# A change to a kernel

A Trainium2 kernel in raw Bass. Each change is traced through the code before it is run; then its result is given, and at the end why.

## The inputs

From the reference program:

~~~python
kernel_name = 'mk_adj_ffn_d1_adj_256_90e4c5'
~~~

The reference program's inputs, by name, type and shape:

~~~text
x: float32 [4096, 256]
adj: float32 [4096, 4096]
L0_gnn_W: float32 [256, 256]
L0_gnn_a: float32 [512]
L0_ffn_Wr: float32 [256, 8]
L0_ffn_br: float32 [8]
L0_ffn_ln_g: float32 [8, 256]
L0_ffn_ln_b: float32 [8, 256]
L0_ffn_W1: float32 [8, 256, 1024]
L0_ffn_b1: float32 [8, 1024]
L0_ffn_W2: float32 [8, 1024, 256]
L0_ffn_b2: float32 [8, 256]
~~~

## The kernel

This version passes the check below. Parts that the changes do not touch are left out, as marked.

~~~python
from contextlib import ExitStack
import concourse.bass as bass
from concourse import mybir
ALU = mybir.AluOpType
ACT = mybir.ActivationFunctionType
F32 = mybir.dt.float32
F16 = mybir.dt.float16
BF16 = mybir.dt.bfloat16
U32 = mybir.dt.uint32
I32 = mybir.dt.int32
P = 128
SLOPE = 0.2
LN_EPS = 1e-5
MASKED = 1.0e15
LOSCALE = 1024.0
DUMP = 256
PSCALE = 1024.0
def build(nc, x, adj, gnn_w, gnn_a, w_r, b_r, ln_g, ln_b, w1, b1, w2, b2, out):
    N, D = x.shape
    E = w_r.shape[1]
    HID = w1.shape[2]
    T = N // P
    KD = D // P
    HC = HID // P
    G = 4
    GJ = T // G
    GW = GJ * P
    HALF = N // 2
    S = 2
    R = S * P
    REGION = N + R
    ROW = D + 4
    RB = 4
    NBATCH = T // RB
    RING = 2 * RB
    XRING = 6
    CHUNKS = 4
    CW = KD * HID // 2
    GS = G - 1
    TS = GS * GJ
    XC = 8
    TC = T // XC
    NB = 2 * N // R
    FT = NB + E - 1
    NSEG = 2 * E
    XR = 4
    assert D == 256 and HID == 1024 and E == 8 and CW == 1024 and T % 4 == 0 and NB % XR == 0
    rows_dram = nc.dram_tensor("rows_dram", [E * REGION, ROW], F32, kind="Internal").ap()
    wsplit_dram = nc.dram_tensor("wsplit_dram", [E * CHUNKS, P, 2 * CW], F16, kind="Internal").ap()
# ... lines 50 to 54 left out
    with ExitStack() as ctx:
        def sb(name, shape, dt, stack=ctx):
            return stack.enter_context(nc.sbuf_tensor(name, shape, dt))
        def sem(name):
            return ctx.enter_context(nc.semaphore(name))
        def row_like(buffer, start, width):
            return buffer[:, start:start + width]
        tp = [ctx.enter_context(nc.psum_tensor(f"tp{u}", [P, GW], F32)) for u in range(2)]
        acc = [ctx.enter_context(nc.psum_tensor(f"acc{u}", [P, 2 * D], F32)) for u in range(2)]
        xt_ps = ctx.enter_context(nc.psum_tensor("xt_ps", [P, 512], F32))
        rt_ps = ctx.enter_context(nc.psum_tensor("rt_ps", [P, 512], F32))
# ... lines 66 to 84 left out
        wh32 = sb("wh32", [P, GJ, D], F32, front)
        pt_hi = [sb(f"pt_hi{g}", [P, GW], F16, front) for g in range(GS)]
        pt_lo = [sb(f"pt_lo{g}", [P, GW], F16, front) for g in range(GS)]
        pt32 = sb("pt32", [P, GW], F32, front)
        x_late = sb("x_late", [P, N], F32, front)
        wsp = [sb(f"wsp{q}", [P, 2 * CW], F16, front) for q in range(CHUNKS)]
        xnt_b = sb("xnt_b", [P, 2 * D], F32, front)
        xnt = [row_like(xnt_b, u * D, D) for u in range(2)]
# ... lines 93 to 201 left out
        s_t = sem("p_transposed")
        s_hi = sem("p_hi_done")
        s_lo = sem("p_lo_done")
        s_av = sem("av_done")
        s_x1 = sem("x1_step")
# ... lines 207 to 209 left out
        s_xlp = sem("xl_t_in_psum")
        s_xlt = sem("xl_t_in_sbuf")
        s_nb = sem("row_shift_done")
        s_g2 = sem("logit_scale_done")
# ... lines 214 to 225 left out
        s_wc = [sem(f"w_chunk_hi_loaded{q}") for q in range(CHUNKS)]
        s_wsp = sem("w_chunk_split")
        s_wst = [sem(f"w_chunk_stored{q}") for q in range(CHUNKS)]
        s_tab = sem("table_done")
        s_tail_in = sem("tail_rows_done")
# ... lines 231 to 252 left out
        def chain(eng, sem_, base):
            n = [0]
            def link(ins):
                n[0] += 1
                ins.then_inc(sem_, 1)
                eng.wait_ge(sem_, base + n[0])
            return link, n
        X1 = 4
        TOP = 4
        def halves(t):
            return S if not isinstance(t, int) or t < NB else 1
        def total(t, each):
            return each * S * t if not isinstance(t, int) or t <= NB else each * (S * NB + t - NB)
        def after(o, k, more):
            return XR * o + k + more, (k + more) % XR, o + (k + more) // XR
        def tiles(eng, body):
            for t in range(XR):
                body(t // XR, t % XR)
            with eng.Fori(1, NB // XR - 1) as o:
                for k in range(XR):
                    body(o, k)
            for t in range(NB - XR, FT):
                body(t // XR, t % XR)
        def apart(eng):
            eng.sem_inc(s_apart, 1)
        def within(i, first, last):
            return not isinstance(i, int) or first <= i <= last
        TO = T // 2
        def chunks(chunk):
            for c in range(XC + 1):
                chunk(c, c * TC)
        def in_batch(b):
            return 0 <= b < NBATCH
        def x_tile(i):
            return x_early[:, i, :] if i < T // 2 else x_rest[:, i - T // 2, :]
        @block.sync
        def _(sp):
            for c in range(XC):
                dst = x_early if c < XC // 2 else x_rest
                at = (c % (XC // 2)) * TC
                sp.dma_start(dst[:, at:at + TC, :], x_view[:, c * TC:(c + 1) * TC, :]).then_inc(s_x[c], 16)
                if c == 0:
                    sp.dma_start(wcat[:, :, 0:D], gnn_w.rearrange("(k p) n -> p k n", p=P)).then_inc(s_par, 16)
                    sp.dma_start(a_rep[:, :, :],
                                 gnn_a.rearrange("(o k d) -> o k d", o=1, k=2).broadcast_to([P, 2, D])).then_inc(s_par, 16)
            def load_adj(i, h):
                sp.dma_start(adj_sb[:, h * HALF:(h + 1) * HALF], adj_tiles[i, :, h * HALF:(h + 1) * HALF]).then_inc(s_adj[h], 16)
            def load_w(e, q):
                src = w1_view[e, q] if q < 2 else w2_view[e, q - 2]
                dst = wf[q]
                if q >= 2:
                    dst = dst.rearrange("p (c d) -> p c d", d=D)
                sp.dma_start(dst, src).then_inc(s_wf[q], 16)
            def store_w(e, q):
                sp.wait_ge(s_wsp, CHUNKS * e + q + 1)
                sp.dma_start(wsplit_dram[CHUNKS * e + q], wsp[q][:, :]).then_inc(s_wst[q], 16)
            load_adj(0, 0)
            load_adj(0, 1)
            with nc.allow_non_contiguous_dma(reason="one column for each partition"):
                sp.dma_start(g_cols[:, :, :], ln_g.rearrange("e (k p) -> p e k", p=P)).then_inc(s_par2, 16)
                sp.dma_start(b_cols[:, :, :], ln_b.rearrange("e (k p) -> p e k", p=P)).then_inc(s_par2, 16)
                sp.dma_start(b1_cols[:, :, :], b1.rearrange("e (c p) -> p e c", p=P)).then_inc(s_par2, 16)
            sp.dma_start(w_r_sb[:, :, :], w_r.rearrange("(k p) e -> p k e", p=P)).then_inc(s_par2, 16)
            sp.dma_start(b_r_rep[:, :], b_r.rearrange("(o e) -> o e", o=1).broadcast_to([P, E])).then_inc(s_par2, 16)
            def store_x1(n):
                sp.wait_ge(s_x1, X1 * n + 3)
                sp.dma_start(out_view[:, n, :], x1[n % XRING][:, :]).then_inc(s_out, 16)
            def load_x1(n):
                if n >= XRING:
                    sp.wait_ge(s_row, n - XRING + 1)
                    sp.wait_ge(s_out, 16 * (n - XRING + 2))
                sp.dma_start(x1[n % XRING][:, :], x_view[:, n, :]).then_inc(s_xr[n % XRING], 16)
            def tile_step(i):
                e, q = i // CHUNKS, i % CHUNKS
                if i >= CHUNKS:
                    store_x1(i - CHUNKS)
                if i + 1 < T:
                    for h in range(2):
                        sp.wait_ge(s_mk[h], i + 1)
                        load_adj(i + 1, h)
                if e > 0:
                    store_w(e - 1, q)
                load_w(e, q)
                load_x1(i)
            sp.wait_ge(s_pc, 8)
            sp.dma_start(out[N:N + R, :].rearrange("(s p) d -> p s d", p=P),
                         zrow[:, 0:S * D].rearrange("p (s d) -> p s d", s=S)).then_inc(s_out, 16)
            sp.wait_ge(s_xnt_ps, T)
            for i in range(T):
                tile_step(i)
                if i == CHUNKS:
                    sp.dma_start(b2_rep[:, :], b2.rearrange("(o e) d -> o (e d)", o=1).broadcast_to([P, E * D])).then_inc(s_b2, 16)
            for q in range(CHUNKS):
                store_w(E - 1, q)
            def load_chunk(j):
                sp.dma_start(w_sb[:, j * 2 * CW:(j + 1) * 2 * CW], wsplit_dram[j]).then_inc(s_we[j // CHUNKS], 16)
            for h in range(2):
                sp.wait_ge(s_mk[h], T)
            for q in range(CHUNKS):
                sp.wait_ge(s_wst[q], 16 * E)
                load_chunk(q)
            sp.wait_ge(s_b, T)
            for q in range(CHUNKS):
                load_chunk(CHUNKS + q)
            for n in range(T - CHUNKS, T):
                store_x1(n)
            sp.wait_ge(s_tail_in, 1)
            for k in range(0, E, 2):
                row = sp.value_load(tail_row[0:1, k:k + 1], min_val=0, max_val=E * REGION - R)
                sp.dma_start(rows_dram[bass.ds(row, R), :].rearrange("(s p) d -> p s d", p=P),
                             zrow[:, :].rearrange("p (s d) -> p s d", s=S)).then_inc(s_tail, 16)
            sp.wait_ge(s_tail, 16 * E)
            for r in range(RING):
                sp.wait_ge(s_sc[r], 32 * T // RING)
            sp.wait_ge(s_av, G * T)
            sp.wait_ge(s_tab, 1)
            for r in range(XR):
                sp.wait_ge(s_xs[r], 16)
            for e in range(E):
                sp.wait_ge(s_we[e], 16 * CHUNKS)
                sp.sem_inc(s_wr, CHUNKS)
                if 0 < e < E - 1:
                    for q in range(CHUNKS):
                        load_chunk(CHUNKS * (e + 1) + q)
            sp.wait_ge(s_ysc, total(FT, 16))
        @block.gpsimd
        def _(pool):
# ... lines 380 to 408 left out
            def cast_w(e, q):
                if e > 0:
                    pool.wait_ge(s_wst[q], 16 * e)
                src = w1_view[e, q] if q < 2 else w2_view[e, q - 2]
                dst = wsp[q][:, 0:CW]
                if q >= 2:
                    dst = dst.rearrange("p (c d) -> p c d", d=D)
                pool.dma_start(dst, src).then_inc(s_wc[q], 16)
            def w_rest(e, q):
                pool.wait_ge(s_wf[q], 16 * e + 16)
                pool.wait_ge(s_wc[q], 16 * e + 16)
                pool.tensor_tensor(wf[q], wf[q], wsp[q][:, 0:CW], ALU.subtract).then_inc(s_wp, 1)
            def row_scales(b):
                m = mv[b % 2]
                r = rs[b % 2]
                pool.wait_ge(s_mv1, RB * b + RB)
                pool.tensor_scalar(va[:, 0:RB], m[:, :, 1], 1.0 + LN_EPS, LN_EPS * LN_EPS, ALU.mult, ALU.add).then_inc(s_ve, 1)
                pool.tensor_scalar(va[:, RB:2 * RB], m[:, :, 1], 1.0, LN_EPS, ALU.mult, ALU.add).then_inc(s_ve, 1)
                pool.wait_ge(s_ve, 2 * b + 2)
                pool.tensor_tensor(r[:, :], va[:, :], half_neg[:, 0:2 * RB], ALU.pow).then_inc(s_r1, 1)
                pool.wait_ge(s_r1, b + 1)
                pool.tensor_tensor(mr[:, :], m[:, :, 0], r[:, 0:RB], ALU.mult).then_inc(s_mr, 1)
                pool.tensor_tensor(gs[:, :], va[:, 0:RB], r[:, 0:RB], ALU.mult).then_inc(s_mr, 1)
                pool.wait_ge(s_mr, 2 * b + 1)
                pool.tensor_scalar(nb[b % 2][:, :], mr[:, :], -1.0, 0.0, ALU.mult, ALU.add).then_inc(s_nb, 1)
                pool.wait_ge(s_mr, 2 * b + 2)
                pool.tensor_tensor(g2[b % 2][:, :], gs[:, :], r[:, RB:2 * RB], ALU.mult).then_inc(s_g2, 1)
            def gates(b):
                at = RB * (b % 2)
                row = rows[:, at:at + RB, :]
                pool.wait_ge(s_ge, b + 1)
                pool.tensor_scalar(both[:, :], exp_gap[:, :], 1.0, 1.0, ALU.mult, ALU.add).then_inc(s_gt, 1)
                pool.tensor_copy(row[:, :, D], dest[:, RB * b:RB * b + RB]).then_inc(s_meta, 1)
                pool.wait_ge(s_gt, 4 * b + 1)
                pool.tensor_tensor(first[:, :], both[:, :], neg_one[:, :], ALU.pow).then_inc(s_gt, 1)
                pool.wait_ge(s_top2, TOP * b + 3)
                pool.tensor_scalar(row[:, :, D + 3], idxf[:, :, 0], 1.0, 1.0, ALU.mult, ALU.add).then_inc(s_meta, 1)
                pool.wait_ge(s_gt, 4 * b + 2)
                pool.tensor_tensor(row[:, :, D + 1], exp_gap[:, :], first[:, :], ALU.mult).then_inc(s_gt, 1)
                pool.wait_ge(s_gt, 4 * b + 3)
                pool.tensor_tensor(row[:, :, D + 2], first[:, :], row[:, :, D + 1], ALU.subtract).then_inc(s_gt, 1)
            def scatter_rows(b, k):
                pool.wait_ge(s_slot, b + 1)
                pool.wait_ge(s_meta, 2 * b + 2)
                pool.wait_ge(s_gt, 4 * b + 4)
                for c in range(2):
                    pool.indirect_dma_start(
                        out=rows_dram[:, :], out_offset=bass.IndirectOffsetOnAxis(ap=slot[b % 2][:, k, c:c + 1], axis=0),
                        in_=rows[:, RB * (b % 2) + k, :], in_offset=None).then_inc(s_sc[RB * (b % 2) + k], 16)
            def attend(i):
                b, q = i // RB - 2, i % RB
                if in_batch(b):
                    if q == 0:
                        gates(b)
                    scatter_rows(b, q)
                if q == 0 and in_batch(b + 1):
                    row_scales(b + 1)
                if i + 1 < T:
                    w_rest((i + 1) // CHUNKS, (i + 1) % CHUNKS)
                if i + 2 < T:
                    cast_w((i + 2) // CHUNKS, (i + 2) % CHUNKS)
            cast_w(0, 0)
            cast_w(0, 1)
            w_rest(0, 0)
            for i in range(T + RB):
                attend(i)
            gates(NBATCH - 1)
            for k in range(RB):
                scatter_rows(NBATCH - 1, k)
            for r in range(RING):
                pool.wait_ge(s_sc[r], 32 * T // RING)
            for q in range(CHUNKS):
                pool.wait_ge(s_wst[q], 16 * E)
            pool.wait_ge(s_av, G * T)
            pool.wait_ge(s_tab, 1)
            pool.iota(dump[:, :], [[P, S]], base=N, channel_multiplier=1,
                      allow_small_or_imprecise_dtypes=True).then_inc(s_du, 1)
            pool.wait_ge(s_du, 1)
            def index(t, r, o):
                e = pool.value_load(table_e[0:1, bass.ds(t, 1)], min_val=0, max_val=E - 1)
                pool.wait_ge(s_xs[r], 16 * o + 16)
                apart(pool)
                ns = halves(t)
                for s in range(ns):
                    pool.tensor_scalar(dz[:, s:s + 1], xs[r][:, s, D + 3:D + 4], 0.0, dump[:, s:s + 1], ALU.is_equal,
                                       ALU.mult).then_inc(s_dz, 1)
                pool.tensor_copy(expert[:, :], iota_e1[:, bass.ds(e, 1)]).then_inc(s_ex, 1)
                pool.wait_ge(s_dz, total(t + 1, 1))
                apart(pool)
                for s in range(ns):
                    pool.tensor_scalar(yidx[r][:, s:s + 1], xs[r][:, s, D:D + 1], 1.0, dz[:, s:s + 1], ALU.mult,
                                       ALU.add).then_inc(s_yi, 1)
                pool.wait_ge(s_ex, t + 1)
                apart(pool)
                for s in range(ns):
# ... lines 504 to 508 left out
            def scatter_y(t, r):
                pool.wait_ge(s_yi, total(t + 1, 1))
                pool.wait_ge(s_y, t + 1)
                if within(t, 1, FT):
                    pool.wait_ge(s_ysc, total(t, 16))
                apart(pool)
                for s in range(halves(t)):
                    pool.indirect_dma_start(
                        out=out[:, :], out_offset=bass.IndirectOffsetOnAxis(ap=yidx[r][:, s:s + 1], axis=0),
                        in_=y_sb[r % 2][:, s, :], in_offset=None, compute_op=ALU.add).then_inc(s_ysc, 16)
            def ffn(o, k):
                if within(XR * o + k, 0, FT - 3):
                    index(*after(o, k, 2))
                scatter_y(XR * o + k, k)
# ... lines 523 to 527 left out
        def _(pe):
            pe.wait_ge(s_pc, 8)
            def project_t(i, k4):
                u = k4 % 2
                pe.wait_ge(s_xn, i + 1)
                if within(i, 2, T):
                    pe.wait_ge(s_xnt, i - 1)
                for k in range(KD):
                    m = pe.transpose(tp[u][:, k * P:(k + 1) * P], xn4[k4][:, k * P:(k + 1) * P], ident[:, :])
                m.then_inc(s_xnt_ps, 1)
            def project(i, u):
                pe.wait_ge(s_xnt, i + 1)
                if within(i, 2, T):
                    pe.wait_ge(s_whl, i - 1)
                    pe.wait_ge(s_tr, 2 * i - 2)
                for k in range(KD):
                    pe.matmul(tp[u][:, 512:512 + D + 2], xnt[u][:, k * P:(k + 1) * P], wcat[:, k, :],
                              start=(k == 0), stop=(k == KD - 1))
                for k in range(KD):
                    m = pe.matmul(acc[u][:, 0:P], wa_rep[:, k, :], xnt[u][:, k * P:(k + 1) * P],
                                  start=(k == 0), stop=(k == KD - 1))
                m.then_inc(s_wh, 1)
            def first_steps(c, start):
                for k in range(min(TC, T + 2 - start)):
                    first_step(start + k, k)
            def first_step(i, k):
                u = k % 2
                if within(i, 0, T - 1):
                    project_t(i, k)
                if isinstance(i, int) and i == 1:
                    pe.wait_ge(s_wa, 1)
                if within(i, 1, T):
                    project(i - 1, 1 - u)
            chunks(first_steps)
            def p_transpose(i, u, g):
                if g % 2 == 0:
                    pe.wait_ge(s_e[g // 2], i + 1)
                if g == 1:
                    if within(i, 1, T):
                        pe.wait_ge(s_hi, G * i)
                elif g > 1 or within(i, 1, T):
                    pe.wait_ge(s_lo, GS * i + max(g - 1, 0))
                for c in range(GJ):
                    m = pe.transpose(tp[g % 2][:, c * P:(c + 1) * P], sc[u][:, (GJ * g + c) * P:(GJ * g + c + 1) * P], ident[:, :])
                m.then_inc(s_t, 1)
            def av(i, u, g):
                o = acc[u][:, 0:D]
                if g < GS:
                    pe.wait_ge(s_lo, GS * i + g + 1)
                else:
                    pe.wait_ge(s_hi, G * i + G)
                if g == 0 and within(i, 2, T):
                    pe.wait_ge(s_x1, X1 * (i - 2) + 3)
                for c in range(GJ):
                    j = GJ * g + c
                    cols = slice(c * P, (c + 1) * P)
                    if g < GS:
                        pe.matmul(o, pt_hi[g][:, cols], wh[:, j, 0, :], start=(j == 0), stop=False)
                        pe.matmul(o, pt_hi[g][:, cols], wh[:, j, 1, :], start=False, stop=False)
                        m = pe.matmul(o, pt_lo[g][:, cols], wh[:, j, 0, :], start=False, stop=False)
                    else:
                        m = pe.matmul(o, pt32[:, cols], wh32[:, c, :], start=False, stop=(c == GJ - 1))
                m.then_inc(s_av, 1)
            def router_t(b, h):
                pe.wait_ge(s_row, RB * b + 2 * h + 2)
                for j in range(2):
                    for k in range(KD):
                        m = pe.transpose(xt_ps[:, (j * KD + k) * P:(j * KD + k + 1) * P],
                                         rows[:, RB * (b % 2) + 2 * h + j, k * P:(k + 1) * P], ident[:, :])
                m.then_inc(s_xlp, 1)
            def router_mm(b, h):
                pe.wait_ge(s_xlt, 2 * b + h + 1)
                if b > 0:
                    pe.wait_ge(s_slot, b)
                for j in range(2):
                    o = rt_ps[:, (2 * h + j) * E:(2 * h + j + 1) * E]
                    for k in range(KD):
                        m = pe.matmul(o, xnt_b[:, (j * KD + k) * P:(j * KD + k + 1) * P], w_r_sb[:, k, :], start=(k == 0),
                                      stop=(k == KD - 1))
                m.then_inc(s_lg, 1)
            def router_pos(b):
                pe.wait_ge(s_oh, b + 1)
                for k in range(RB):
                    o = rt_ps[:, 64 + k * E:64 + (k + 1) * E]
                    pe.matmul(o, tri[:, :], oh[:, k, :], start=True, stop=(k == 0))
                    for j in range(k):
                        pe.matmul(o, ones[:, :], oh[:, j, :], start=False, stop=(j == k - 1))
                for k in range(RB):
                    m = pe.matmul(rt_ps[:, 64 + RB * E:64 + RB * E + E], ones[:, :], oh[:, k, :], start=(k == 0), stop=(k == RB - 1))
                m.then_inc(s_pos, 1)
            def attend(i):
                u, b, q = i % 2, i // RB - 1, i % RB
                now = i < T
                if now:
                    p_transpose(i, u, 0)
                    p_transpose(i, u, 1)
                if 1 <= i <= T:
                    av(i - 1, 1 - u, 3)
                if in_batch(b) and q in (1, 2):
                    router_t(b, q - 1)
                if now:
                    av(i, u, 0)
                if in_batch(b) and q in (1, 2):
                    router_mm(b, q - 1)
                if in_batch(b) and q == 3:
                    router_pos(b)
                if now:
                    p_transpose(i, u, 2)
                    av(i, u, 1)
                    p_transpose(i, u, 3)
                    av(i, u, 2)
            pe.wait_ge(s_whl, T)
            for i in range(T + RB):
                attend(i)
            def ffn_t(t, r, o):
                pe.wait_ge(s_xs[r], 16 * o + 16)
                if within(t, 1, FT):
                    pe.wait_ge(s_xg, t)
                ns = halves(t)
                for k in range(KD):
                    for s in range(ns):
                        m = pe.transpose(xt_ps[:, (k * ns + s) * P:(k * ns + s + 1) * P], xs[r][:, s, k * P:(k + 1) * P],
                                         ident[:, :])
                m.then_inc(s_xtp, 1)
            def expert_of(t):
                return pe.value_load(table_e[0:1, bass.ds(t, 1)], min_val=0, max_val=E - 1)
            def up(t):
                e = expert_of(t)
                pe.wait_ge(s_wr, e * CHUNKS + CHUNKS)
                pe.wait_ge(s_xh, t + 1)
                rt = halves(t) * P
                for c in range(HC):
                    if c % (HC // 2) == 0 and within(t, 1, FT):
                        pe.wait_ge(s_ge1, 2 * t - 1 + c // (HC // 2))
                    o = tp[c // 4][:, (c % 4) * rt:(c % 4 + 1) * rt]
                    for k in range(KD):
                        at = e * (CHUNKS * 2 * CW) + k * 2 * CW + c * P
                        w_hi = w_sb[:, bass.ds(at, P)]
                        w_lo = w_sb[:, bass.ds(at + CW, P)]
                        cols = slice(k * rt, (k + 1) * rt)
                        pe.matmul(o, w_hi, x_hi[:, cols], start=(k == 0), stop=False)
# ... lines 669 to 694 left out
            def ffn(o, k):
                t = XR * o + k
                if within(t, 0, FT - 2):
                    up(t + 1)
                if within(t, 0, FT - 3):
                    ffn_t(*after(o, k, 2))
                down(t, k % 2)
            tiles(pe, ffn)
        @block.scalar
        def _(act):
            def mask(n, u, h):
                act.wait_ge(s_adj[h], 16 * (n + 1))
                if within(n, 2, T):
                    act.wait_ge(s_b, n - 1)
                cols = slice(h * HALF, (h + 1) * HALF)
                act.activation(bias_sb[u][:, cols], adj_sb[:, cols], ACT.Relu, bias=big[:, 0:1], scale=-3.0e38).then_inc(s_mk[h], 1)
            def first_steps(c, start):
                if XC - 2 <= c < XC:
                    mask(0, 0, c - XC + 2)
                for k in range(min(TC, T + 2 - start)):
                    first_step(start + k, k % 2)
# ... lines 716 to 730 left out
            chunks(first_steps)
            def exps(n, u, h):
                if h == 0:
                    act.wait_ge(s_b, n + 1)
                cols = slice(h * HALF, (h + 1) * HALF)
                act.activation(sc[u][:, cols], sc[u][:, cols], ACT.Exp, bias=mn[u][:, 0:1], scale=-1.0,
                               accum_out=rsum[u][:, h:h + 1]).then_inc(s_e[h], 1)
            def p_hi(i, g):
                act.wait_ge(s_t, G * i + g + 1)
                if within(i, 1, T):
                    act.wait_ge(s_av, G * i + g - 3)
                dst = pt_hi[g] if g < GS else pt32
                act.activation(dst[:, :], tp[g % 2][:, :], ACT.Copy, scale=PSCALE).then_inc(s_hi, 1)
            def normalise(b, k):
                act.wait_ge(s_nb, b + 1)
                if b > 1:
                    act.wait_ge(s_sc[RB * (b % 2) + k], 32 * (b // 2))
                at = RB * (b % 2) + k
                act.activation(rows[:, at, 0:D], x1[(RB * b + k) % XRING][:, :], ACT.Identity, bias=nb[b % 2][:, k:k + 1],
                               scale=rs[b % 2][:, k:k + 1]).then_inc(s_row, 1)
            def gate_exp(b):
                act.wait_ge(s_top, b + 1)
                if b > 0:
                    act.wait_ge(s_gt, 4 * b)
                act.activation(exp_gap[:, :], gap_l[:, :], ACT.Exp).then_inc(s_ge, 1)
            def w_scaled(n):
                q = n % CHUNKS
                act.wait_ge(s_wp, n + 1)
                act.activation(wsp[q][:, CW:2 * CW], wf[q], ACT.Copy, scale=LOSCALE).then_inc(s_wsp, 1)
            def router(b, h):
                act.wait_ge(s_xlp, 2 * b + h + 1)
                if b + h > 0:
                    act.wait_ge(s_lg, 2 * b + h)
                act.activation(xnt_b[:, :], xt_ps[:, :], ACT.Copy).then_inc(s_xlt, 1)
            def attend(i):
                u, b, q = i % 2, i // RB - 1, i % RB
                now = i < T
                ahead = i + 2 < T
                if now:
                    p_hi(i, 0)
                    p_hi(i, 1)
                if ahead:
                    mask(i + 2, u, 0)
                if in_batch(b) and q in (1, 2):
                    router(b, q - 1)
                if in_batch(b) and q == 3:
                    gate_exp(b)
                if ahead:
                    mask(i + 2, u, 1)
                if now:
                    p_hi(i, 2)
                if i + 1 < T:
                    exps(i + 1, 1 - u, 0)
                if now:
                    p_hi(i, 3)
                if i + 1 < T:
                    exps(i + 1, 1 - u, 1)
                if now:
                    w_scaled(i)
                if in_batch(b) and q == 0:
                    for k in range(RB):
                        normalise(b, k)
            mask(1, 1, 0)
            mask(1, 1, 1)
            exps(0, 0, 0)
            exps(0, 0, 1)
            for i in range(T + RB):
                attend(i)
            act.wait_ge(s_tail_in, 1)
            for k in range(1, E, 2):
                row = act.value_load(tail_row[0:1, k:k + 1], min_val=0, max_val=E * REGION - R)
                act.dma_start(rows_dram[bass.ds(row, R), :].rearrange("(s p) d -> p s d", p=P),
                              zrow[:, :].rearrange("p (s d) -> p s d", s=S)).then_inc(s_tail, 16)
            def load_x(t, r, o):
                if within(t, XR, FT):
                    act.wait_ge(s_xtp, t - XR + 1)
                    act.wait_ge(s_wt, t - XR + 1)
                row = act.value_load(table_row[0:1, bass.ds(t, 1)], min_val=0, max_val=E * REGION - R)
                ns = halves(t)
                act.dma_start(xs[r][:, 0:ns, :],
                              rows_dram[bass.ds(row, ns * P), :].rearrange("(s p) d -> p s d", p=P)).then_inc(s_xs[r], 16)
            def expert_of(t):
                return act.value_load(table_e[0:1, bass.ds(t, 1)], min_val=0, max_val=E - 1)
            def scaled(t):
                e = expert_of(t)
                act.wait_ge(s_xtp, t + 1)
                if within(t, 1, FT):
                    act.wait_ge(s_xh, t)
                rt = halves(t) * P
                for k in range(KD):
                    ins = act.activation(xg[:, k * rt:(k + 1) * rt], xt_ps[:, k * rt:(k + 1) * rt], ACT.Identity,
                                         bias=b_cols[:, bass.ds(e, 1), k], scale=g_cols[:, bass.ds(e, 1), k])
                ins.then_inc(s_xg, 1)
            def gelu(t, half):
                e = expert_of(t)
                act.wait_ge(s_g1, 2 * t + 1 + half)
                if half == 0 and within(t, 1, FT):
                    act.wait_ge(s_hh, t)
                rt = halves(t) * P
                for c in range(half * HC // 2, (half + 1) * HC // 2):
                    ins = act.activation(hf[:, c * rt:(c + 1) * rt], tp[half][:, (c % 4) * rt:(c % 4 + 1) * rt], ACT.Gelu,
                                         bias=b1_cols[:, bass.ds(e, 1), c])
                ins.then_inc(s_ge1, 1)
# ... lines 834 to 836 left out
            for q in range(CHUNKS):
                act.wait_ge(s_wst[q], 16 * E)
            act.wait_ge(s_tail, 16 * E)
            act.wait_ge(s_av, G * T)
# ... lines 841 to 846 left out
            def ffn(o, k):
                t = XR * o + k
                if within(t, 0, FT - 2):
                    gelu(t + 1, 0)
                if within(t, 0, FT - 3):
                    scaled(t + 2)
                if within(t, 0, FT - 2):
                    gelu(t + 1, 1)
                if within(t, 0, FT - XR - 1):
                    load_x(*after(o, k, XR))
            tiles(act, ffn)
        @block.vector
        def _(dve):
            link, n = chain(dve, s_ds, 0)
            link(dve.memset(big[:, :], MASKED))
            def project_a():
                dve.wait_ge(s_par, 16 * 2)
                dve.wait_ge(s_pc, 8)
                for k in range(KD):
                    for h in range(2):
                        ins = dve.tensor_tensor_reduce(wjunk[k][:, h * D:(h + 1) * D], wcat[:, k, 0:D], a_rep[:, h, :], 1.0, 0.0,
                                                       ALU.mult, ALU.add, wcat[:, k, D + h:D + h + 1])
                link(ins)
                for k in range(KD):
                    ins = dve.tensor_scalar(wa_rep[:, k, :], ones[:, :], wcat[:, k, D + 1:D + 2], None, ALU.mult)
                ins.then_inc(s_wa, 1)
            def stats(i):
                dve.bn_stats(bst[:, i, :], x_tile(i)).then_inc(s_st, 1)
# ... lines 875 to 888 left out
            def normalise(i, k):
                if within(i, TC, T):
                    dve.wait_ge(s_xnt_ps, i - TC + 1)
                dve.tensor_scalar(xn4[k][:, :], x_tile(i), mean[:, i:i + 1], rstd[:, i:i + 1],
                                  ALU.subtract, ALU.mult).then_inc(s_xn, 1)
            def first_steps(c, start):
                more = c + 1 < XC
                for k in range(min(TC, T + 2 - start)):
                    if k == 0 and more:
                        moments(c + 1)
                    if k == 2 and more:
                        dve.wait_ge(s_rstd, c + 2)
                        dve.wait_ge(s_mean, c + 2)
# ... lines 902 to 907 left out
            def first_step(i, k):
                if within(i, 0, T - 3):
                    normalise(i + 2, (k + 2) % TC)
                if within(i, 2, T + 1):
                    n, u = i - 2, k % 2
                    dve.wait_ge(s_whh, n + 1)
                    ins = dve.tensor_copy(s_col[:, n:n + 1], tp[u][:, 512 + D:512 + D + 1])
                    if n < TS:
                        ins = dve.tensor_tensor(wh[:, n, 1, :], tp[u][:, 512:512 + D], wh[:, n, 0, :], ALU.subtract)
                    ins.then_inc(s_whl, 1)
# ... lines 918 to 937 left out
            def scores(n, u, h):
                if within(n, 2, T):
                    dve.wait_ge(s_t, G * (n - 2) + 2 * h + 2)
                cols = slice(h * HALF, (h + 1) * HALF)
                dve.scalar_tensor_tensor(out=sc[u][:, cols], in0=t_row[:, cols], scalar=s_col8[:, bass.ds(n, 1)],
                                         in1=t2_row[:, cols], op0=ALU.add, op1=ALU.min).then_inc(s_c, 1)
            def masked(n, u):
                dve.wait_ge(s_c, 2 * n + 2)
                dve.wait_ge(s_dg, n + 1)
                apart(dve)
                dve.tensor_tensor_reduce(sc[u][:, :], sc[u][:, :], bias_sb[u][:, :], 1.0, 3.0e38,
                                         ALU.add, ALU.min, mn[u][:, 0:1]).then_inc(s_b, 1)
            def diagonal(n, u):
                for h in range(2):
                    dve.wait_ge(s_mk[h], n + 1)
                diag = bias_sb[u][:, n * P:(n + 1) * P]
                dve.tensor_tensor(diag, diag, off_diag[:, :], ALU.mult).then_inc(s_dg, 1)
            def p_lo(i, g):
                dve.wait_ge(s_hi, G * i + g + 1)
                dve.scalar_tensor_tensor(out=pt_lo[g][:, :], in0=tp[g % 2][:, :], scalar=PSCALE, in1=pt_hi[g][:, :],
                                         op0=ALU.mult, op1=ALU.subtract).then_inc(s_lo, 1)
            def row_sum(n, u):
                dve.wait_ge(s_e[1], n + 1)
                dve.tensor_scalar(rinv[:, 0:1], rsum[u][:, 0:1], rsum[u][:, 1:2], PSCALE, ALU.add, ALU.mult).then_inc(s_x1, 1)
            def row_reciprocal(n):
                dve.wait_ge(s_x1, X1 * n + 1)
                dve.reciprocal(rinv[:, 1:2], rinv[:, 0:1]).then_inc(s_x1, 1)
            def add_attention(n, u):
                x = x1[n % XRING]
                dve.wait_ge(s_av, G * n + G)
                dve.wait_ge(s_x1, X1 * n + 2)
                dve.wait_ge(s_xr[n % XRING], 16 * (n // XRING + 1))
                dve.scalar_tensor_tensor(out=x[:, :], in0=acc[u][:, 0:D], scalar=rinv[:, 1:2], in1=x[:, :],
                                         op0=ALU.mult, op1=ALU.add).then_inc(s_x1, 1)
            def stats1(n):
                dve.wait_ge(s_x1, X1 * n + 3)
                dve.bn_stats(bs1[:, :], x1[n % XRING][:, :]).then_inc(s_x1, 1)
            def moments1(n):
                b = n // RB
                dve.wait_ge(s_x1, X1 * n + 4)
                if b > 1:
                    dve.wait_ge(s_nb, b - 1)
                dve.bn_aggr(mv[b % 2][:, n % RB, :], bs1[:, :]).then_inc(s_mv1, 1)
            def each(col, width):
                return col.rearrange("p (k a) -> p k a", a=1).broadcast_to([P, RB, width])
            def every(row):
                return row.rearrange("p (a e) -> p a e", a=1).broadcast_to([P, RB, E])
            def logits(b):
                dve.wait_ge(s_lg, 2 * b + 2)
                dve.wait_ge(s_g2, b + 1)
                dve.tensor_tensor(lg[:, :, :], rt_ps[:, 0:RB * E].rearrange("p (k e) -> p k e", e=E), each(g2[b % 2][:, :], E),
                                  ALU.mult).then_inc(s_lgm, 1)
                dve.wait_ge(s_lgm, 2 * b + 1)
                dve.tensor_tensor(lg[:, :, :], lg[:, :, :], every(b_r_rep[:, :]), ALU.add).then_inc(s_lgm, 1)
            def largest(b):
                dve.wait_ge(s_lgm, 2 * b + 2)
                for k in range(RB):
                    ins = dve.max(top8[:, k, :], lg[:, k, :])
                ins.then_inc(s_top2, 1)
            def experts(b):
                dve.wait_ge(s_top2, TOP * b + 1)
                for k in range(RB):
                    ins = dve.max_index(idx8[:, k, :], top8[:, k, :], lg[:, k, :])
                ins.then_inc(s_top2, 1)
            def keep_top(b):
                if b > 0:
                    dve.wait_ge(s_ge, b)
                    dve.wait_ge(s_meta, 2 * b)
                dve.tensor_tensor(gap_l[:, :], top8[:, :, 1], top8[:, :, 0], ALU.subtract).then_inc(s_top, 1)
                dve.wait_ge(s_top2, TOP * b + 2)
                dve.tensor_copy(idxf[:, :, :], idx8[:, :, 0:2]).then_inc(s_top2, 1)
            def one_hots(b):
                dve.wait_ge(s_top2, TOP * b + 3)
                dve.tensor_tensor(oh1[:, :, :], every(iota_e[:, :]), idxf[:, :, 0:1].broadcast_to([P, RB, E]), ALU.is_equal)
                dve.tensor_tensor(oh2[:, :, :], every(iota_e[:, :]), idxf[:, :, 1:2].broadcast_to([P, RB, E]),
                                  ALU.is_equal).then_inc(s_top2, 1)
                dve.wait_ge(s_top2, TOP * b + 4)
                dve.tensor_tensor(oh[:, :, :], oh1[:, :, :], oh2[:, :, :], ALU.add).then_inc(s_oh, 1)
            def choose_rows(b):
                dve.wait_ge(s_pos, b + 1)
                dve.tensor_tensor(posb[:, :, :], rt_ps[:, 64:64 + RB * E].rearrange("p (k e) -> p k e", e=E), every(count[:, :]),
                                  ALU.add).then_inc(s_next, 1)
                dve.wait_ge(s_next, 3 * b + 1)
                dve.tensor_tensor(count[:, :], rt_ps[:, 64 + RB * E:64 + RB * E + E], count[:, :], ALU.add)
                dve.tensor_tensor(junk[0][:, :, :], oh1[:, :, :], posb[:, :, :], ALU.mult)
                dve.tensor_tensor(junk[1][:, :, :], oh2[:, :, :], posb[:, :, :], ALU.mult).then_inc(s_next, 1)
                dve.wait_ge(s_next, 3 * b + 2)
                for c in range(2):
                    ins = dve.tensor_reduce(slotf[:, :, c], junk[c][:, :, :], mybir.AxisListType.X, ALU.add)
                ins.then_inc(s_next, 1)
                dve.wait_ge(s_next, 3 * b + 3)
                if b > 1:
                    for k in range(RB):
                        dve.wait_ge(s_sc[RB * (b % 2) + k], 32 * (b // 2))
                dve.tensor_copy(slot[b % 2][:, :, :], slotf[:, :, :]).then_inc(s_slot, 1)
            def attend(i):
                u = i % 2
                v = 1 - u
                now, ahead, behind = i < T, i + 1 < T, 1 <= i <= T
                b, q = i // RB - 1, i % RB
                here = in_batch(b)
                if behind:
                    row_sum(i - 1, v)
                if ahead:
                    diagonal(i + 1, v)
                if behind:
                    row_reciprocal(i - 1)
                if now:
                    p_lo(i, 0)
                    p_lo(i, 1)
                if ahead:
                    masked(i + 1, v)
                if behind:
                    add_attention(i - 1, v)
                    stats1(i - 1)
                if here and q == 2:
                    logits(b)
                if behind:
                    moments1(i - 1)
                if here and q == 2:
                    largest(b)
                if now:
                    p_lo(i, 2)
                if here and q == 2:
                    experts(b)
                if i + 2 < T:
                    scores(i + 2, u, 0)
                if here and q == 2:
                    keep_top(b)
                    one_hots(b)
                if here and q == 3:
                    choose_rows(b)
                if i + 2 < T:
                    scores(i + 2, u, 1)
            diagonal(0, 0)
            for h in range(2):
                scores(0, 0, h)
            masked(0, 0)
            for h in range(2):
                scores(1, 1, h)
            for i in range(T + RB):
                attend(i)
            dve.wait_ge(s_slot, NBATCH)
            dve.tensor_copy(tail_row[0:1, :], count[0:1, :]).then_inc(s_tail_in, 1)
            dve.wait_ge(s_t, G * T)
            link, n = chain(dve, s_ds, base)
            cnt, half, pair_n, odd, all_odd, end2, twice = (small[0:1, k * E:(k + 1) * E] for k in range(7))
            size, cum, one, jump_n = (small[0:1, (8 + 2 * k) * E:(10 + 2 * k) * E] for k in range(4))
            as_int = twice.bitcast(I32)
            link(dve.scalar_tensor_tensor(out=cnt, in0=iota_e[0:1, :], scalar=-float(REGION), in1=count[0:1, :], op0=ALU.mult, op1=ALU.add))
            link(dve.tensor_scalar(as_int, cnt, P / 2 - 0.5, 1.0 / P, ALU.add, ALU.mult))
            link(dve.tensor_copy(half, as_int))
            link(dve.tensor_scalar(as_int, half, -0.5, 0.5, ALU.add, ALU.mult))
            link(dve.tensor_copy(pair_n, as_int))
            link(dve.scalar_tensor_tensor(out=odd, in0=pair_n, scalar=-2.0, in1=half, op0=ALU.mult, op1=ALU.add))
            link(dve.tensor_reduce(all_odd[:, 0:1], odd, mybir.AxisListType.X, ALU.min))
            link(dve.tensor_tensor(pair_n[:, E - 1:E], pair_n[:, E - 1:E], all_odd[:, 0:1], ALU.add))
            link(dve.tensor_tensor(odd[:, E - 1:E], odd[:, E - 1:E], all_odd[:, 0:1], ALU.subtract))
            dve.tensor_scalar(size[:, 0:E], pair_n, 2.0, None, ALU.mult)
            dve.tensor_copy(size[:, E:NSEG], odd)
            link(dve.memset(one, 1.0))
            link(dve.tensor_tensor_scan(cum, one, size, 0.0, ALU.mult, ALU.add))
            dve.tensor_scalar(jump_n[:, 0:E], pair_n, -float(R), float(REGION), ALU.mult, ALU.add)
            dve.tensor_scalar(jump_n[:, E:NSEG], odd, -float(P), float(REGION), ALU.mult, ALU.add)
            link(dve.tensor_tensor(end2[:, 0:E - 1], pair_n[:, 1:E], pair_n[:, 0:E - 1], ALU.subtract))
            dve.tensor_tensor(end2[:, E - 1:E], pair_n[:, 0:1], cnt[:, 0:1], ALU.bypass)
            link(dve.tensor_scalar(end2[:, 0:E - 1], end2[:, 0:E - 1], float(R), None, ALU.mult))
            link(dve.tensor_tensor(jump_n[:, E:NSEG - 1], jump_n[:, E:NSEG - 1], end2[:, 0:E - 1], ALU.add))
            link(dve.tensor_scalar(end2[:, E - 1:E], end2[:, E - 1:E], float(R), -float(E * REGION), ALU.mult, ALU.add))
            link(dve.tensor_tensor(jump_n[:, E - 1:E], jump_n[:, E - 1:E], end2[:, E - 1:E], ALU.add))
            ended, jump = (tb[0:1, k * NSEG * FT:(k + 1) * NSEG * FT].rearrange("o (k t) -> o k t", k=NSEG) for k in range(2))
            ex, row, past, place, late = (tb[0:1, (2 * NSEG + k) * FT:(2 * NSEG + k + 1) * FT] for k in range(5))
            pairs = cum[:, E - 1:E]
# ... lines 1111 to 1132 left out
            for q in range(CHUNKS):
                dve.wait_ge(s_wst[q], 16 * E)
            def split_x(t):
                dve.wait_ge(s_xg, t + 1)
                if within(t, 1, FT):
                    dve.wait_ge(s_g1, 2 * t)
                cols = slice(0, halves(t) * KD * P)
                dve.tensor_copy(x_hi[:, cols], xg[:, cols]).then_inc(s_xc, 1)
                dve.tensor_scalar(x_down[:, cols], xg[:, cols], 1.0 / LOSCALE, None, ALU.mult).then_inc(s_xc, 1)
                dve.wait_ge(s_xc, 2 * t + 2)
                dve.tensor_tensor(x_lo[:, cols], xg[:, cols], x_hi[:, cols], ALU.subtract).then_inc(s_xh, 1)
            def split_h(t, u):
                dve.wait_ge(s_ge1, 2 * t + 2)
                if within(t, 2, FT):
                    dve.wait_ge(s_down, t - 1)
                cols = slice(0, halves(t) * HC * P)
                dve.tensor_copy(h_hi[u][:, cols], hf[:, cols]).then_inc(s_hc, 1)
                dve.wait_ge(s_hc, t + 1)
                dve.tensor_tensor(h_lo[u][:, cols], hf[:, cols], h_hi[u][:, cols], ALU.subtract).then_inc(s_hh, 1)
# ... lines 1152 to 1173 left out
            def ffn(o, k):
                t = XR * o + k
                if within(t, 0, FT - 3):
                    split_x(t + 2)
                if within(t, 0, FT - 2):
                    split_h(t + 1, (k + 1) % 2)
                result(t, k)
            tiles(dve, ffn)
_INS = ["x", "adj", "L0_gnn_W", "L0_gnn_a", "L0_ffn_Wr", "L0_ffn_br", "L0_ffn_ln_g", "L0_ffn_ln_b",
        "L0_ffn_W1", "L0_ffn_b1", "L0_ffn_W2", "L0_ffn_b2"]
def kernel(**inputs):
# ... lines 1185 to 1190 left out
    for name in _INS:
        a = _np.ascontiguousarray(inputs[name])
        arrays[f"in_{name}"] = a
        args.append(nc.dram_tensor(f"in_{name}", a.shape, _mybir.dt.from_np(a.dtype), kind="ExternalInput").ap())
    n, d = inputs["x"].shape
    args.append(nc.dram_tensor("out_0", (n + DUMP, d), _mybir.dt.float32, kind="ExternalOutput").ap())
# ... lines 1197 to 1200 left out
~~~

## The check

Each version is built for the chip and then run in the instruction-level simulator with its race detector on. The run must end, and the outputs must be finite and agree with the reference within bounds. A version can fail by a data race, a semaphore race, a deadlock, NaN or inf, wrong values, a read of memory that it has not written, or a refusal by the build. The simulator fills memory that was never written with NaN and refuses most reads of bytes that still belong to an earlier tile. The race detector takes semaphore waits and drains, with what follows from them, as order. Queue order serves between TensorE's matmuls and transposes, except in the row-tile case below; on another engine it does not order a compute instruction's write after an earlier compute instruction's read, whatever the distance. It also counts as data races, when nothing orders them, two engines on one PSUM bank and 32-partition quadrant, reads included; two matmuls from different row tiles of one tiling mode into one bank and quadrant; and two Pool instructions in which different Q7 cores both read or both write the same 16 partitions, the cores being counted from each operand's start partition. A wait on an engine's compute instruction covers its earlier compute instructions. Most reads of SBUF or PSUM bytes last written under another tensor's name are refused, padding included.

## Change 1, to the kernel above

~~~diff
--- before.py
+++ after.py
@@ -303,9 +303,9 @@
                 if q >= 2:
                     dst = dst.rearrange("p (c d) -> p c d", d=D)
                 sp.dma_start(dst, src).then_inc(s_wf[q], 16)
-            def store_w(e, q):
-                sp.wait_ge(s_wsp, CHUNKS * e + q + 1)
-                sp.dma_start(wsplit_dram[CHUNKS * e + q], wsp[q][:, :]).then_inc(s_wst[q], 16)
+            def store_w(j):
+                sp.wait_ge(s_wsp, j + 1)
+                sp.dma_start(wsplit_dram[j], wsp[j % CHUNKS][:, :]).then_inc(s_wst[j % CHUNKS], 16)
             load_adj(0, 0)
             load_adj(0, 1)
             with nc.allow_non_contiguous_dma(reason="one column for each partition"):
@@ -330,8 +330,8 @@
                     for h in range(2):
                         sp.wait_ge(s_mk[h], i + 1)
                         load_adj(i + 1, h)
-                if e > 0:
-                    store_w(e - 1, q)
+                if i >= 3:
+                    store_w(i - 3)
                 load_w(e, q)
                 load_x1(i)
             sp.wait_ge(s_pc, 8)
@@ -342,8 +342,8 @@
                 tile_step(i)
                 if i == CHUNKS:
                     sp.dma_start(b2_rep[:, :], b2.rearrange("(o e) d -> o (e d)", o=1).broadcast_to([P, E * D])).then_inc(s_b2, 16)
-            for q in range(CHUNKS):
-                store_w(E - 1, q)
+            for j in range(T - 3, T):
+                store_w(j)
             def load_chunk(j):
                 sp.dma_start(w_sb[:, j * 2 * CW:(j + 1) * 2 * CW], wsplit_dram[j]).then_inc(s_we[j // CHUNKS], 16)
             for h in range(2):
@@ -456,21 +456,21 @@
                         out=rows_dram[:, :], out_offset=bass.IndirectOffsetOnAxis(ap=slot[b % 2][:, k, c:c + 1], axis=0),
                         in_=rows[:, RB * (b % 2) + k, :], in_offset=None).then_inc(s_sc[RB * (b % 2) + k], 16)
             def attend(i):
-                b, q = i // RB - 2, i % RB
+                b, q = (i - 1) // RB - 2, (i - 1) % RB
                 if in_batch(b):
                     if q == 0:
                         gates(b)
                     scatter_rows(b, q)
-                if q == 0 and in_batch(b + 1):
-                    row_scales(b + 1)
                 if i + 1 < T:
                     w_rest((i + 1) // CHUNKS, (i + 1) % CHUNKS)
+                if i % RB == 0 and in_batch(i // RB - 1):
+                    row_scales(i // RB - 1)
                 if i + 2 < T:
                     cast_w((i + 2) // CHUNKS, (i + 2) % CHUNKS)
             cast_w(0, 0)
             cast_w(0, 1)
             w_rest(0, 0)
-            for i in range(T + RB):
+            for i in range(T + RB + 1):
                 attend(i)
             gates(NBATCH - 1)
             for k in range(RB):
@@ -562,11 +562,12 @@
             def p_transpose(i, u, g):
                 if g % 2 == 0:
                     pe.wait_ge(s_e[g // 2], i + 1)
-                if g == 1:
-                    if within(i, 1, T):
-                        pe.wait_ge(s_hi, G * i)
-                elif g > 1 or within(i, 1, T):
-                    pe.wait_ge(s_lo, GS * i + max(g - 1, 0))
+                if g == 0 and i > 0:
+                    pe.wait_ge(s_lo, GS * i)
+                if g == 1 and i > 0:
+                    pe.wait_ge(s_hi, G * i)
+                if g > 1:
+                    pe.wait_ge(s_lo, GS * i + g - 1)
                 for c in range(GJ):
                     m = pe.transpose(tp[g % 2][:, c * P:(c + 1) * P], sc[u][:, (GJ * g + c) * P:(GJ * g + c + 1) * P], ident[:, :])
                 m.then_inc(s_t, 1)
@@ -590,6 +591,8 @@
                 m.then_inc(s_av, 1)
             def router_t(b, h):
                 pe.wait_ge(s_row, RB * b + 2 * h + 2)
+                if b + h > 0:
+                    pe.wait_ge(s_xlt, 2 * b + h)
                 for j in range(2):
                     for k in range(KD):
                         m = pe.transpose(xt_ps[:, (j * KD + k) * P:(j * KD + k + 1) * P],
@@ -622,20 +625,23 @@
                     p_transpose(i, u, 0)
                     p_transpose(i, u, 1)
                 if 1 <= i <= T:
+                    av(i - 1, 1 - u, 2)
                     av(i - 1, 1 - u, 3)
-                if in_batch(b) and q in (1, 2):
-                    router_t(b, q - 1)
+                if in_batch(b) and q == 1:
+                    router_t(b, 0)
                 if now:
+                    p_transpose(i, u, 2)
                     av(i, u, 0)
-                if in_batch(b) and q in (1, 2):
-                    router_mm(b, q - 1)
+                if in_batch(b) and q == 1:
+                    router_mm(b, 0)
+                    router_t(b, 1)
                 if in_batch(b) and q == 3:
                     router_pos(b)
                 if now:
-                    p_transpose(i, u, 2)
+                    p_transpose(i, u, 3)
                     av(i, u, 1)
-                    p_transpose(i, u, 3)
-                    av(i, u, 2)
+                if in_batch(b) and q == 1:
+                    router_mm(b, 1)
             pe.wait_ge(s_whl, T)
             for i in range(T + RB):
                 attend(i)
@@ -771,22 +777,22 @@
                     p_hi(i, 1)
                 if ahead:
                     mask(i + 2, u, 0)
-                if in_batch(b) and q in (1, 2):
-                    router(b, q - 1)
+                if i + 1 < T:
+                    exps(i + 1, 1 - u, 0)
+                    exps(i + 1, 1 - u, 1)
+                if in_batch(b) and q == 1:
+                    router(b, 0)
+                if now:
+                    p_hi(i, 2)
+                    w_scaled(i)
+                if ahead:
+                    mask(i + 2, u, 1)
+                if in_batch(b) and q == 1:
+                    router(b, 1)
                 if in_batch(b) and q == 3:
                     gate_exp(b)
-                if ahead:
-                    mask(i + 2, u, 1)
-                if now:
-                    p_hi(i, 2)
-                if i + 1 < T:
-                    exps(i + 1, 1 - u, 0)
                 if now:
                     p_hi(i, 3)
-                if i + 1 < T:
-                    exps(i + 1, 1 - u, 1)
-                if now:
-                    w_scaled(i)
                 if in_batch(b) and q == 0:
                     for k in range(RB):
                         normalise(b, k)
@@ -1036,37 +1042,39 @@
                 now, ahead, behind = i < T, i + 1 < T, 1 <= i <= T
                 b, q = i // RB - 1, i % RB
                 here = in_batch(b)
+                if ahead:
+                    diagonal(i + 1, v)
                 if behind:
                     row_sum(i - 1, v)
                 if ahead:
-                    diagonal(i + 1, v)
+                    masked(i + 1, v)
                 if behind:
                     row_reciprocal(i - 1)
                 if now:
                     p_lo(i, 0)
-                    p_lo(i, 1)
-                if ahead:
-                    masked(i + 1, v)
-                if behind:
-                    add_attention(i - 1, v)
-                    stats1(i - 1)
                 if here and q == 2:
                     logits(b)
-                if behind:
-                    moments1(i - 1)
+                if now:
+                    p_lo(i, 1)
                 if here and q == 2:
                     largest(b)
-                if now:
-                    p_lo(i, 2)
-                if here and q == 2:
-                    experts(b)
                 if i + 2 < T:
                     scores(i + 2, u, 0)
                 if here and q == 2:
+                    experts(b)
+                if behind:
+                    add_attention(i - 1, v)
+                if here and q == 3:
                     keep_top(b)
                     one_hots(b)
-                if here and q == 3:
-                    choose_rows(b)
+                if behind:
+                    stats1(i - 1)
+                if q == 0 and in_batch(b - 1):
+                    choose_rows(b - 1)
+                if behind:
+                    moments1(i - 1)
+                if now:
+                    p_lo(i, 2)
                 if i + 2 < T:
                     scores(i + 2, u, 1)
             diagonal(0, 0)
@@ -1077,6 +1085,7 @@
                 scores(1, 1, h)
             for i in range(T + RB):
                 attend(i)
+            choose_rows(NBATCH - 1)
             dve.wait_ge(s_slot, NBATCH)
             dve.tensor_copy(tail_row[0:1, :], count[0:1, :]).then_inc(s_tail_in, 1)
             dve.wait_ge(s_t, G * T)
~~~

### Trace

1. Hunks, in order.
- `store_w(j)`: same wait and DMA, flat index; touches `s_wsp`, `s_wst`, `wsp`.
- `tile_step`: stores chunk i-3 instead of i-4; the SP tail stores T-3..T-1.
- Pool `attend`: gates and scatters one trip later, `w_rest` before `row_scales`, T+RB+1 trips.
- `p_transpose`: waits rewritten. `router_t`: new wait on `s_xlt`.
- PE `attend`: `av(.,2)` moves to the next trip, `p_transpose` 2 and 3 earlier, both router halves in q==1.
- ACT `attend`: `exps`, `w_scaled`, `mask`, router and `gate_exp` reordered.
- DVE `attend`: `masked` earlier, `p_lo(i,2)` later, `keep_top`/`one_hots` at q==3, `choose_rows` at the next q==0, the last after the loop.

2. Sizes: `load_w(e, q)` over T trips with E=8 and CHUNKS=4 gives T=32, NBATCH=8, GJ=8. Each `tp` tensor spans two banks; each `acc` is one bank.

3. Is every chunk stored once? Trip 3 stores 0, trip 4 stores 1, trip 31 stores 28, and the tail stores 29, 30, 31. `load_w` of chunk i overwrites `wf[i%4]`, last read by `w_scaled(i-4)`; `store_w(i-3)` waits `s_wsp` >= i-2, which needs the later `w_scaled(i-3)`. At i=4 that is `s_wsp` >= 2, and chunk 0 is finished.

4. `cast_w(j)` in Pool trip j-2 waits for the store of j-4, now in SP trip j-1. That SP trip needs `mask(j-1)` (ACT trip j-3), `w_scaled(j-4)` and the output of `add_attention(j-5)`. All lie behind, so no cycle forms. The second half of `wsp` is written by `w_scaled` after `s_wp`, which follows `s_wc`, which follows the store.

5. `p_transpose` counts. g=0 writes `tp[0]` after `s_lo` >= 3i, namely `p_lo(i-1,2)`, which itself followed `p_hi(i-1,2)`. g=1 waits `s_hi` >= 4i, the last reader `p_hi(i-1,3)`. g=2 waits 3i+1 (`p_lo(i,0)`), g=3 waits 3i+2 (`p_lo(i,1)`). The old expressions give the same numbers: no bank overlap on `tp`.

6. `s_av` order is av(i-1,2), av(i-1,3), av(i,0), av(i,1), still 4i+g+1 for tile i. `p_hi(i,2)` waits `s_av` >= 4i-1, exactly av(i-1,2), so `pt_hi[2]` is free, and `p_lo(i,2)` follows through `s_hi`. `p_hi(i,3)` waits 4i. av(i-1,2) and av(i,0) use opposite `acc` banks; av(i,0) waits `s_x1` >= 4(i-2)+3 for the old reader.

7. Can the main ring deadlock? At i=5, DVE needs `s_mk` >= 7 for `diagonal(6)` (ACT trip 4) and `s_e[1]` >= 5 for `row_sum(4)`; `masked(6)` then gives `s_b`=7. ACT after `p_hi` 0 and 1 runs mask(7,0), then `exps(6)` on that value. PE needs `s_lo` 15 for `p_transpose(5,0)`, from DVE trip 4. `add_attention(4)` needs `s_av`=20, reached before `p_transpose(5,2)`. `p_lo(5,2)` comes last on DVE, and only av(5,2) and `p_transpose(6,0)` want it. At i=0 `masked(1)` uses mask(1,1,.) and scores(1,1,.) issued beforehand. At i=32 PE still runs av(31,2) and av(31,3). The ring advances.

8. Could `exps(i+1)` overwrite `rsum` early? It waits for `masked(i+1)`, which follows `row_sum(i-1)` on DVE; the wait covers it. `stats1(n)` rewrites `bs1` read by `moments1(n-1)`: its wait on `add_attention(n)` covers that earlier DVE instruction. `rinv[:,1:2]` is rewritten after `stats1(n-1)` waited for `add_attention(n-1)`.

9. `scores(i+2,u,0)` now precedes `add_attention`, but waits `s_t` >= 4i+2, both first groups of `sc[u]`; h=1 waits 4i+4. PE reaches the latter with only `p_lo(i,1)`, already issued.

10. Router at q==1 (batch b). PE: router_t(b,0), router_mm(b,0), router_t(b,1), router_mm(b,1). Does router_t(b,1) overwrite `xt_ps` while ACT reads? The new `s_xlt` >= 2b+1 waits for router(b,0); router_t(b,0) waits 2b. Router(b,1) rewrites `xnt_b` after `s_lg` >= 2b+1. ACT reaches it past `p_hi(i,2)`, whose transpose precedes router_mm(b,0) on PE. No cycle.

11. `rt_ps`: `router_mm(b,.)` at trip 4b+5 waits `s_slot` >= b, from `choose_rows(b-1)` at DVE trip 4b+4. `logits(b)` at 4b+6 waits both matmul halves. `router_pos(b)` at 4b+7 waits `s_oh` from `one_hots(b)`, behind the logits read. `choose_rows(b)` waits `s_pos`. Every PE/DVE pair on that bank is ordered.

12. `keep_top(b)` at 4b+7 waits `s_ge` >= b and `s_meta` >= 2b; Pool's `gates(b-1)` sits at trip 4b+5. Its scatters need `s_slot` >= b, given at 4b+4. `gate_exp(b)` waits `keep_top(b)`, which precedes `p_lo(i,2)`. `oh` is rewritten after `choose_rows(b-1)` waited `s_pos`, and `oh1`/`oh2` after its own later waits. `s_top2` still counts largest, experts, copy, one_hots.

13. Pool's delay: `normalise(b,3)` at ACT trip 4b+4 needs scatter_rows(b-2,3), now Pool trip 4b+4 at its head. It also needs `row_scales(b)`, now after w_rest(4b+5). That takes load_w(4b+5) in SP trip 4b+5: `s_mk` >= 4b+6 (ACT trip 4b+3), `s_wsp` >= 4b+3, and load_x1(4b+4) before it with `s_row` >= 4b-1, from normalise(b-1). All lie behind `normalise(b)`. For b=7 the scatter (5,3) is trip 32 and `choose_rows(5)` trip 28.

14. Ends: Pool trips 33..36 scatter batch 6; batch 7 follows. DVE runs `choose_rows(6)` at 32 and `choose_rows(7)` after the loop, `router_pos(7)` being PE trip 35. The Pool temporaries `gs`, `va`, `first` keep their waits: `gs(b)` follows `logits(b-1)`, which waited `s_g2`, through `s_mv1`.

15. SP loads `w_sb` after `s_b` >= T, and `masked(31)` is now earlier. The `w_sb` overlay is declared in left-out lines; `masked` still follows every `mask`, and both bias reads are covered. Other overlap is not shown.

16. Weighing: no fault was met. The riskiest new access is router_t(b,1) rewriting `xt_ps` within the same trip; `pe.wait_ge(s_xlt, 2 * b + h)` closes it. The residual risk is the unseen overlay of `w_sb`. The forecast is a pass.

Verdict before the run: it passes the check (chance of passing: 86 in 100).

### Result

The version passed the check.

## Why change 1 passed

A near version deadlocked:

~~~text
DeadlockException: Deadlock detected!
simulate(): machine quiescent with 5 timeline(s) still parked — deadlock:
  The program has branches, so an instruction said to be still to come may never run.
  Core 0: DVE is stuck at I-18654 (EventSemaphore, just after kernel.py:1139): rows_scattered3 (Sem170) is 96 and must be >= 128. Everything found on this core that adds to it has run; PL I-1069 (DMACopy, kernel.py:455) is the last in program order.
  Core 0: SP is stuck at I-524 (EventSemaphore, just after kernel.py:362): rows_scattered3 (Sem170) is 96 and must be >= 128. Everything found on this core that adds to it has run; PL I-1069 (DMACopy, kernel.py:455) is the last in program order.
[cut]
~~~

From that version to this one:

~~~diff
--- before.py
+++ after.py
@@ -471,5 +471,5 @@
             cast_w(0, 1)
             w_rest(0, 0)
-            for i in range(T + RB):
+            for i in range(T + RB + 1):
                 attend(i)
             gates(NBATCH - 1)
~~~

The change delays scatters by one Pool trip: `b, q = (i - 1) // RB - 2, (i - 1) % RB`. With T=32 and RB=4, `scatter_rows(6, 3)` falls on i=36. Only `for i in range(T + RB + 1):` reaches that trip; the code after the loop scatters batch 7 alone.

The near version has `range(T + RB)` and stops at i=35, which is (6, 2). Ring slot `RB * (b % 2) + k` for (6, 3) is 3. That slot should be filled by batches 0, 2, 4 and 6, two DMAs of 16 each, so 4 × 32 = 128. Without batch 6 it stops at 96. The message says so: `rows_scattered3 (Sem170) is 96 and must be >= 128`, with everything that adds to it already run. SP is parked at `sp.wait_ge(s_sc[r], 32 * T // RING)`, where 32 × 32 / 8 = 128. The DVE wait for 128 is in left-out lines, since `choose_rows` asks at most 96.

The deciding rule comes from the code and the message: a final wait must not ask for more than the increments that the shifted loop and the code after it issue. In the passing version the extra trip supplies the last 32. The waits of `p_transpose` on `s_lo` and `s_hi` keep their old counts.

On a chip. No chip run of this version is shown, and a pass in the simulator leaves that open.

The trace in hindsight. The forecast was right. Step 14 decided it: "Pool trips 33..36 scatter batch 6" is the count that the near version misses, though step 16 ranked another place as riskiest.

Step 7: "`p_lo(5,2)` comes last on DVE" is false; `scores(i + 2, u, 1)` follows it.

Step 9: "with only `p_lo(i,1)`" is false; on the way to `s_t` 4i+4, PE also waits `s_hi` >= 4i in av(i-1,3) and `s_e[1]` >= i+1 in `p_transpose(i,2)`.

The wait named in step 16 holds, but `router_mm(b, 0)` already waits `s_xlt` >= 2b+1 before `router_t(b, 1)`.

Step 15: "SP loads `w_sb` after `s_b` >= T" is false for the first four chunks; `load_chunk(q)` for them follows the `s_mk` and `s_wst` waits and comes before `sp.wait_ge(s_b, T)`, which only chunks 4 to 7 and later ones follow.

Step 15 also rested on left-out declarations for the `w_sb` overlay; the pass settles that doubt for the simulator only.

To carry over. When a software-pipelined step is moved a trip later by an index offset, recompute the last trip that runs it, and compare the semaphore total with each final wait.
